# A change to a kernel

A Trainium2 kernel in Tile for eight cores. Each change is traced through the code before it is run; then its result is given, and at the end why.

## The inputs

From the reference program:

~~~python
kernel_name = 'mk_sandwich_d2_jaxref_r8_98d689'
~~~

The reference program's inputs, by name, type and shape, before any split over the cores:

~~~text
L0_attn_batch: bfloat16 [16, 512, 128]
L0_attn_W_qkv: bfloat16 [128, 384]
L0_attn_u_qkv: bfloat16 [384]
L0_attn_sigma_qkv: bfloat16 [1]
L0_attn_W_proj: bfloat16 [128, 128]
L0_attn_u_proj: bfloat16 [128]
L0_attn_sigma_proj: bfloat16 [1]
L0_ffn_W_gate: bfloat16 [128, 8]
L0_ffn_W1: bfloat16 [8, 128, 512]
L0_ffn_b1: bfloat16 [8, 512]
L0_ffn_W2: bfloat16 [8, 512, 128]
L0_ffn_b2: bfloat16 [8, 128]
L1_attn_Wq: bfloat16 [128, 128]
L1_attn_bq: bfloat16 [128]
L1_attn_Wk: bfloat16 [128, 128]
L1_attn_bk: bfloat16 [128]
L1_attn_Wv: bfloat16 [128, 128]
L1_attn_bv: bfloat16 [128]
L1_attn_Wo: bfloat16 [128, 128]
L1_attn_bo: bfloat16 [128]
L1_attn_pos_emb: bfloat16 [1, 8, 125]
L1_ffn_Win: bfloat16 [128, 64]
L1_ffn_bin_: bfloat16 [64]
L1_ffn_W1: bfloat16 [64, 16]
L1_ffn_b1: bfloat16 [64, 16]
L1_ffn_W2: bfloat16 [64, 16]
L1_ffn_b2: bfloat16 [64]
L1_ffn_Wout: bfloat16 [64, 128]
L1_ffn_bout: bfloat16 [128]
~~~

## The kernel

This version passes the check below. Parts that the changes do not touch are left out, as marked.

~~~python
import contextlib
import re
import numpy as np
import concourse.bass as bass
from concourse import mybir
A = mybir.ActivationFunctionType
O = mybir.AluOpType
X = mybir.AxisListType.X
f32, bf, f16 = mybir.dt.float32, mybir.dt.bfloat16, mybir.dt.float16
PSUM = bass.MemoryType.PSUM
RG = [list(range(8))]
EPS = 1e-5
S8 = 8.0 ** -0.5
SAFE = 80.0
def input_shard_spec():
    return {"L0_attn_batch": (("core_a", "core_b", "hbm"), None, None)}
def _consts():
    p = np.arange(128)
    c = {}
    c["ident"] = np.eye(128)
    col = np.arange(64)
    c["sel"] = ((p[:, None] // 32 == col[None] // 16) & (p[:, None] % 16 == 15 - 2 * (col[None] % 8) - col[None] // 8 % 2)).astype(float)
# ... lines 23 to 39 left out
    ma = (p[:, None] // 32 == np.arange(4)[None]).astype(float)
# ... lines 41 to 66 left out
BETA = {'attn0': -407.6, 'attn1': -619.6, 'attn2': 50.8, 'attn3': 187.7,
    'post0': -348.0, 'post1': -307.6, 'post2': 42.3, 'post3': 366.5, 'moe0': 37.3, 'moe1': 99.2, 'moe2': 5.0, 'moe3': 266.2, 'l10': 65.1, 'l11': -231.9, 'l12': -26.6, 'l13': 2.8, 'ffn0': -291.8, 'ffn1': 17.5, 'ffn2': -236.1, 'ffn3': 68.9, 'first': -206.6, 'prep1': 289.3, 'prep2': 141.4}
class Root:
    def __init__(self, pool, shape, dtype, name, tag=None, bufs=1, psum=False, real=None):
        self.pool, self.shape, self.dtype, self.name, self.tag, self.bufs, self.psum = pool, list(shape), dtype, name, tag, bufs, psum
        self.real = real
        self.acc = []
        self.avail = 0.0
        self.uses = 0
        self.end = 0.0
        self.alloc = real is not None
        self.fill = False
    def get(self):
        if self.real is None:
            self.real = self.pool.tile(self.shape, self.dtype, name=self.name, tag=self.tag or self.name, bufs=self.bufs)
        return self.real
    @property
    def root(self):
        return self
    def __getitem__(self, idx):
        return Lz(self, (), self.shape, None, False)[idx]
class Lz:
    def __init__(self, root, chain, shape, box, bc):
        self.root, self.chain, self.shape, self.box, self.bc = root, chain, list(shape), box, bc
    def _n(self, step, shape, box=None, bc=False):
        return Lz(self.root, self.chain + (step,), shape, box or self.box, self.bc or bc)
    def __getitem__(self, idx):
# ... lines 94 to 105 left out
    def rearrange(self, pat, **sizes):
        return self._n(("rearrange", (pat,), sizes), _shape_rearrange(self.shape, pat, sizes))
    def unsqueeze(self, a):
        s = list(self.shape)
        s.insert(a, 1)
        return self._n(("unsqueeze", (a,), {}), s)
    def to_broadcast(self, shape):
        return self._n(("to_broadcast", (shape,), {}), shape, bc=self.shape[-1] != shape[-1])
    def partition_size(self):
        return self.shape[0]
    def free_size(self):
        n = 1
        for s in self.shape[1:]:
            n *= s
        return n
    def res(self):
        x = self.root.get()
        for m, a, k in self.chain:
            x = getattr(x, m)(*a, **k)
        return x
def _res(x):
    return x.res() if isinstance(x, Lz) else x
def _over(a, b):
    return all(p < s and r < q for (p, q), (r, s) in zip(a, b))
class Gate:
    def __init__(self, root):
        self.root = Gate.Only()
        self.root.acc = [root.acc[-1]]
# ... lines 134 to 137 left out
class Rec:
    XLAT = 0.22
    SLAT = 0.14
    def __init__(self):
        self.ops = []
        self.chunk = 0
        self.after = ()
        self.buf = None
    @contextlib.contextmanager
    def group(self):
        self.buf = []
        yield
        b, self.buf = self.buf, None
        fs = [a[1] for a, _, _ in b]
        def emit():
            for f in fs:
                f()
        ns = sum((a[3] for a, _, _ in b), ())
        self.add([("P", emit, sum(a[2] for a, _, _ in b), ns, sum(a[4] for a, _, _ in b))], [x for _, r, _ in b for x in r], [x for _, _, w in b for x in w])
    def add(self, alts, reads, writes, lat=0.0):
        o = Op()
        o.alts, o.lat, o.chunk, o.succ, o.cp = alts, lat, self.chunk, [], 0.0
        deps = {p for ap in self.after for box, p, w in ap.root.acc if w}
        for ap in reads:
            for box, p, w in ap.root.acc:
                if w and _over(box, ap.box):
                    deps.add(p)
        for ap in writes:
            for box, p, w in ap.root.acc:
                if _over(box, ap.box):
                    deps.add(p)
        o.undo = [(r, list(r.acc)) for r in {id(ap.root): ap.root for ap in list(reads) + list(writes)}.values()]
        for ap in reads:
            ap.root.acc.append((ap.box, len(self.ops), False))
        for ap in writes:
            r = ap.root
            if not (r.acc and len(alts) == 1 and alts[0][0] == "P"):
                r.acc = [t for t in r.acc if not all(a <= p and q <= b for (p, q), (a, b) in zip(t[0], ap.box))]
            r.acc.append((ap.box, len(self.ops), True))
        o.deps = deps
        o.roots = list({id(ap.root): ap.root for ap in list(reads) + list(writes)}.values())
        for r in o.roots:
            r.uses += 1
        o.n = len(self.ops)
        self.ops.append(o)
        return o
    def drop(self):
        o = self.ops.pop()
        for r, acc in o.undo:
            r.acc = acc
            r.uses -= 1
        return o.alts
    def tie(self):
        first, drains = {}, {}
        for o in self.ops:
            for r in o.roots:
                if r.psum and r.tag == "ps":
                    first.setdefault(id(r), (r, o))
                    if o.alts[0][0] != "P":
                        drains.setdefault(id(r), []).extend(x for x in o.roots if x.tag and not x.psum and x is not r)
        for k, (r, o) in first.items():
            for x in drains.get(k, ()):
                if x not in o.roots:
                    o.roots.append(x)
                    x.uses += 1
    def schedule(self, beta, engs, fill=None):
# ... lines 204 to 207 left out
        for o in reversed(ops):
            c = min(a[2] for a in o.alts)
            o.cp = c + o.lat + max((ops[s].cp + (Rec.SLAT if ops[s].alts[0][0] == o.alts[0][0] else Rec.XLAT) for s in o.succ), default=0.0)
        key = {o.n: o.cp + beta.get(o.chunk, 0.0) for o in ops}
        free = {e: 0.0 for e in engs}
        slots = {}
        for o in ops:
            for r in o.roots:
                if r.tag:
                    slots.setdefault((id(r.pool), r.tag), [0.0] * r.bufs)
        for o in ops:
            for r in o.roots:
                if r.tag and r.real is not None and not r.alloc:
                    pass
        pre = set()
        for o in ops:
            for r in o.roots:
                if r.tag and r.real is not None and id(r) not in pre:
                    pre.add(id(r))
                    r.alloc = True
                    slots[(id(r.pool), r.tag)].pop()
        TICK, PH, NEED = 3.4133, 2.02, 3060
        cols = {}
        def pe(t, ns):
            k = int((t + PH) / TICK)
            r = 1950.0 if cols.get(k - 1, 0) >= NEED else 1200.0
            return k, sum(max(n / r + 0.002, 0.027) for n in ns)
        rem_pe = {}
        for o in ops:
            if o.alts[0][0] == "P":
                for r in o.roots:
                    rem_pe[id(r)] = rem_pe.get(id(r), 0) + 1
        live = []
        for o in ops:
            o.left = len(o.deps)
        def mark(o):
            o.ready = {}
            for a in o.alts:
                e = a[0]
                t = max([r.avail for r in o.roots], default=0.0)
                for d in o.deps:
                    p = ops[d]
                    t = max(t, p.end + p.lat + ((0.0 if e == "P" else Rec.SLAT) if p.eng == e else Rec.XLAT))
                o.ready[e] = t
            o.left = -1 if any(r.tag and not r.alloc for r in o.roots) else 0
            return o
        ready = [mark(o) for o in ops if not o.left]
# ... lines 255 to 259 left out
        while ready:
# ... lines 261 to 264 left out
            for e in engs:
                cand = []
                for o in ready:
                    for a in o.alts:
# ... lines 269 to 272 left out
                        if o.left < 0:
                            need = {}
                            for r in o.roots:
                                if not r.alloc and r.tag:
                                    k = (id(r.pool), r.tag)
                                    i = need.get(k, 0)
                                    need[k] = i + 1
                                    sl = slots[k]
                                    if i >= len(sl):
                                        ok = False
                                        break
                                    t = max(t, sl[i])
                        if ok and all(
                            max(t, free[e]) + a[2] <= max(t, free[b[0]]) + b[2] + (0.0 if b[0] != "G" else 0.2) for b in o.alts if b is not a
                        ):
                            cand.append((t, -key[o.n], o.n, a))
                if not cand:
                    continue
                te = max(free[e], min(c[0] for c in cand))
                c = min((c for c in cand if c[0] <= te), key=lambda c: c[1:3])
                if best is None or (te, c[1]) < (best[0], best[1][1]):
                    best = (te, c, e)
            if best is None:
                raise RuntimeError("schedule deadlock: " + str(sorted({(r.name, r.tag) for o in ready for r in o.roots if not r.alloc and r.tag and not slots[(id(r.pool), r.tag)]})))
            te, c, e = best
            if e != "X" and blk and blk[0].t <= te:
                e, te = "X", max(blk[0].t, *(free[k] for k in "PVA"))
                c = (te, 0, blk[0].n, blk[0].alts[0])
            o = ops[c[2]]
            if e == "X":
                blk.clear()
                for k in "PVA":
                    free[k] = te + c[3][2]
            a = c[3]
            d = a[2]
            if e == "P":
                while fill and live and te - free["P"] > 0.11:
                    t = free["P"] = max(free["P"], 0.6)
                    k, fd = pe(t, (128,))
                    if cols.get(k, 0) > NEED + 100:
                        free["P"] = t = min(te, (k + 1) * TICK - PH + 1e-6)
                        continue
                    if t + fd > te:
                        break
                    f = Op()
                    f.start, f.end, f.lat, f.eng, f.n = t, t + fd, 0.0, "F", -1
                    f.emit = lambda r=live[-1]: fill(r)
                    done.append(f)
                    free["P"] = t + fd
                    cols[k] = cols.get(k, 0) + 128
                k, d = pe(te, a[3])
                cols[k] = cols.get(k, 0) + a[4]
                for r in o.roots:
                    rem_pe[id(r)] -= 1
                    if r.fill and r not in live:
                        live.append(r)
                    if r in live and not rem_pe[id(r)]:
                        live.remove(r)
            o.start, o.eng, o.emit = te, e, a[1]
# ... lines 332 to 335 left out
            for r in o.roots:
                if r.tag and not r.alloc:
                    slots[(id(r.pool), r.tag)].pop(0)
                    r.alloc = True
                rem[id(r)] -= 1
                r.end = max(r.end, o.end + o.lat)
                if r.tag and not rem[id(r)]:
                    sl = slots[(id(r.pool), r.tag)]
                    sl.append(r.end + Rec.XLAT)
# ... lines 345 to 352 left out
def _aps(args, kw):
    out, w = [], []
    for i, a in enumerate(args):
        if isinstance(a, Lz):
            (w if i == 0 else out).append(a)
    for k, a in kw.items():
        if isinstance(a, Lz):
            (w if k in ("out", "accum_out") else out).append(a)
    return out, w
def _cost(e, m, reads, writes):
    o = writes[0]
    n = o.free_size()
    ps = any(a.root.psum for a in reads + writes)
    if e == "P":
        n = max([n] + [a.free_size() for a in reads[1:2]]) if m != "transpose" else 128
        w = reads[0].partition_size() / 128
        k = n * w
        n = n / 2 if w in (0.25, 0.5) and m != "transpose" and writes[0].root.psum and reads[0].shape[0] in (32, 64) else n
        return n / 1.6e3 + 0.005, (n,), k
    ptr = len([a for a in reads[1:] if a.free_size() == 1])
    if e == "A":
        return n * 0.000833 + (0.051 if reads[0].root.psum else 0.093) + 0.093 * ptr
    if e == "G":
        return n * {"tensor_tensor": 0.00195, "memset": 0.0003, "tensor_copy": 0.0013}.get(m, 0.00093 if m == "tensor_scalar" else 0.00105) + 0.06 + 0.06 * ptr
    big = any(a.root.dtype == f32 for a in [x for x in reads if x.free_size() > 1] + writes)
    base = 0.065 + 0.067 * ptr
    if m in ("tensor_reduce", "bn_stats", "max", "bn_aggr"):
        n = reads[0].free_size()
        rate = 1.0
    elif m == "reciprocal":
        return n / 120 + 0.01
    elif m == "memset":
        rate = 4.0
    elif m == "tensor_tensor_scan":
        rate = 0.5
    elif m == "scalar_tensor_tensor" or any(a.bc for a in reads):
        rate = 1.0
        base -= 0.067 * ptr
    elif ps:
        rate = 1.0 if big else 2.0
# ... lines 393 to 396 left out
    else:
        rate = 1.0
    return n / rate / 960 + base
class Eng:
    def __init__(self, rec, e, eng):
        self.rec, self.e, self.eng = rec, e, eng
    def __getattr__(self, m):
        def f(*args, **kw):
            reads, writes = _aps(args, kw)
            fn = getattr(self.eng, m)
            emit = lambda: fn(*[_res(a) for a in args], **{k: _res(a) for k, a in kw.items()})
            c = _cost(self.e, m, reads, writes)
            a = (self.e, emit, c) if self.e != "P" else (self.e, emit) + c
            if self.rec.buf is not None:
                self.rec.buf.append((a, reads, writes))
                return
            return self.rec.add([a], reads, writes)
        return f
class Pool:
    def __init__(self, pool, psum=False, eager=False, bufs=1):
        self.pool, self.psum, self.eager, self.bufs = pool, psum, eager, bufs
    def tile(self, shape, dtype, name, tag=None, bufs=None):
        if self.eager:
            if tag:
                r = Root(self.pool, shape, dtype, name, tag, 1, self.psum)
                return r
            return Root(self.pool, shape, dtype, name, None, 1, self.psum, self.pool.tile(shape, dtype, name=name))
        return Root(self.pool, shape, dtype, name, tag or name, bufs or self.bufs, self.psum)
def kernel(tc, ins, outs):
    nc = tc.nc
    rec = Rec()
    V, S, G, T = (Eng(rec, e, x) for e, x in (("V", nc.vector), ("A", nc.scalar), ("G", nc.gpsimd), ("P", nc.tensor)))
    D = nc.sync
# ... lines 430 to 436 left out
    sbp = tc.tile_pool(name="sb", bufs=1)
    sb = Pool(sbp.__enter__(), eager=True)
    wkp = tc.tile_pool(name="wk", bufs=2)
    wk = Pool(wkp.__enter__(), bufs=2)
    psp = tc.tile_pool(name="ps", bufs=1, space=PSUM)
    pp = Pool(psp.__enter__(), psum=True)
    xs = [sb.tile([128, 2, 128], bf, name=f"xs{i}") for i in range(4)]
    xin = ins["L0_attn_batch"].rearrange("b (i p) d -> i p b d", p=128)
    dma_t = [0.0]
    def ld(t, src):
        D.dma_start(out=t.res(), in_=src)
        n = 1
        for k in t.shape:
            n *= k
        dma_t[0] += max(0.36, 2 * n / 190e3)
        t.root.avail = dma_t[0] + 2.1
    ld(xs[0][:], xin[0])
    wqkv = sb.tile([128, 384], bf, name="wqkv")
    ld(wqkv[:], ins["L0_attn_W_qkv"][:, :])
    uq = sb.tile([128, 384], bf, name="uq")
    ld(uq[:], ins["L0_attn_u_qkv"][:].unsqueeze(0).to_broadcast([128, 384]))
    c16 = sb.tile([128, nid], f16, name="c16")
    ld(c16[:], c16d[:, :])
    c32 = sb.tile([128, 24], f32, name="c32")
    ld(c32[:], c32d[:, :])
    sg2 = sb.tile([128, 2], bf, name="sg2")
# ... lines 463 to 465 left out
    wp = sb.tile([128, 128], bf, name="wp")
    ld(wp[:], ins["L0_attn_W_proj"][:, :])
    up = sb.tile([128, 128], bf, name="up")
    ld(up[:], ins["L0_attn_u_proj"][:].unsqueeze(0).to_broadcast([128, 128]))
    ld(sg2[:, 1:2], ins["L0_attn_sigma_proj"][:].unsqueeze(0).to_broadcast([128, 1]))
    wg = sb.tile([128, 8], bf, name="wg")
    ld(wg[:], ins["L0_ffn_W_gate"][:, :])
    b2 = sb.tile([8, 128], bf, name="b2")
    ld(b2[:], ins["L0_ffn_b2"][:, :])
    w1 = sb.tile([128, 8, 512], bf, name="w1")
    w1l = sb.tile([128, 8, 512], bf, name="w1l", tag="big")
    w1x = sb.tile([128, 8, 512], f16, name="w1x")
    w2 = sb.tile([128, 8, 4, 128], bf, name="w2")
# ... lines 479 to 482 left out
    w1q = sb.tile([128, 3, 128], bf, name="w1q")
    bqk = sb.tile([128, 3], bf, name="bqk")
# ... lines 485 to 487 left out
    pe = sb.tile([128, 17], bf, name="pe")
    ld(pe[:], ins["L1_attn_pos_emb"][:, :, 0:17].to_broadcast([16, 8, 17]))
    wo = sb.tile([128, 128], bf, name="wo")
    ld(wo[:], ins["L1_attn_Wo"][:, :])
    bo = sb.tile([128, 128], bf, name="bo")
    ld(bo[:], ins["L1_attn_bo"][:].unsqueeze(0).to_broadcast([128, 128]))
    win = sb.tile([128, 2, 64], bf, name="win")
    ld(win[:, 0], ins["L1_ffn_Win"][:, :])
    ld(win[:, 1], ins["L1_ffn_Win"][127:128, :].to_broadcast([128, 64]))
    fr = sb.tile([64, 2, 16], bf, name="fr")
    ld(fr[:, 0], ins["L1_ffn_b1"][:, :])
    ld(fr[:, 1], ins["L1_ffn_W1"][:, :])
    fbn = sb.tile([64, 1], bf, name="fbn")
    ld(fbn[:], ins["L1_ffn_bin_"][:].unsqueeze(1))
    b2c = sb.tile([64, 1], bf, name="b2c")
    ld(b2c[:], ins["L1_ffn_b2"][:].unsqueeze(1))
    wout = sb.tile([64, 128], bf, name="wout")
    ld(wout[:], ins["L1_ffn_Wout"][:, :])
    bout = sb.tile([128, 128], bf, name="bout")
# ... lines 507 to 509 left out
    ident, sel, perm, seg, hb, wsel = (cc16(k) for k in ("ident", "sel", "perm", "seg", "hb", "wsel"))
    m4, m8, ma, mv4, me2, mh2 = c32[:, 0:4], c32[:, 4:12], c32[:, 12:16], c32[:, 16:20], c32[:, 20:22], c32[:, 22:24]
    nb = sb.tile([128, 16], f32, name="nb")
    for n in range(16):
        G.memset(nb[:, n : n + 1], -float(n))
    epst = sb.tile([128, 1], f32, name="epst")
    V.memset(epst[:], EPS)
    zero = sb.tile([128, 512], bf, name="zero")
    V.memset(zero[:], 0.0)
    one = sb.tile([1, 128], f16, name="one")
    V.memset(one[:], 1.0)
    o16 = sb.tile([16, 128], f16, name="o16")
    V.memset(o16[:], 1.0)
    gsm = sb.tile([128, 2], f32, name="gsm")
    xo1s = [sb.tile([128, 256], f16, name=f"xo1{i}") for i in range(2)]
    for t in xo1s:
        G.memset(t[:], 1.0)
    def wt(name, dt=f32, n=512):
        return pp.tile([128, n], dt, name=name, tag="ps", bufs=4)
    def acc(name, shape, tag):
        return pp.tile(shape, f32, name=name, tag="acc", bufs=2)
    def sct(name, shape, tag="sc"):
        return pp.tile(shape, f32, name=name, tag="ps", bufs=4)
    def mmx(out, l, r, start=True, stop=True, **k):
        T.matmul(out, l, r, start=start, stop=stop, skip_group_check=True, **k)
    def both(*fs):
        alts = []
        for f in fs[:-1]:
            f()
            alts += rec.drop()
        fs[-1]()
        rec.ops[-1].alts = alts + rec.ops[-1].alts
    def scaled(o, x, m, engs="VGA"):
        f = {
            "V": lambda: V.tensor_scalar(o, x, m, 1.0, O.mult, O.mult),
            "G": lambda: G.tensor_scalar(o, x, m, 1.0, O.mult, O.mult),
            "A": lambda: S.mul(o, x, m),
        }
        both(*[f[e] for e in engs])
    def relu(o, ps):
        both(lambda: S.activation(o, ps, A.Relu), lambda: V.tensor_scalar(o, ps, 0.0, None, O.max))
    def copy(o, ps):
        both(lambda: S.copy(o, ps), lambda: V.tensor_copy(o, ps))
    def after(*aps):
        rec.after = aps
    def zstart(ps_ap, *aps):
        after(*aps)
        mmx(ps_ap, zero[:, 0:128], zero[:, 0 : ps_ap.free_size()], stop=False)
        after()
    def rstd(var_ap, tag):
        l = wk.tile([128, 2], f32, name="lnv", tag="lnv" + tag)
        S.activation(l[:], var_ap, A.Ln, bias=epst[:])
        r = wk.tile([128, 2], f32, name="rst", tag="rst" + tag)
        S.activation(r[:], l[:], A.Exp, scale=-0.5)
        return r
    def ln_stats(srcs, tag):
        st = wk.tile([128, 2, 6], f32, name="st", tag="st" + tag)
        mv = wk.tile([128, 2, 2], f32, name="mv", tag="mv" + tag)
        for i in range(2):
            V.bn_stats(st[:, i], srcs[i])
            V.bn_aggr(mv[:, i], st[:, i])
        return mv, rstd(mv[:, :, 1], tag)
    def ln_apply(dst, srcs, tag):
        mv, r = ln_stats(srcs, tag)
        nm = wk.tile([128, 2], f32, name="nm", tag="nm" + tag)
        V.scalar_tensor_tensor(nm[:], mv[:, :, 0], -1.0, r[:], O.mult, O.mult)
        for i in range(2):
            both(
                lambda: S.activation(dst[:, i], srcs[i], A.Identity, bias=nm[:, i : i + 1], scale=r[:, i : i + 1]),
                lambda: V.tensor_scalar(dst[:, i], srcs[i], r[:, i : i + 1], nm[:, i : i + 1], O.mult, O.add),
            )
    def ln_residual(dst, ys, xsrc, tag, centered=True):
        mv, r = ln_stats(ys, tag)
        if not centered:
            nm = wk.tile([128, 2], f32, name="nm", tag="nm" + tag)
            V.scalar_tensor_tensor(nm[:], mv[:, :, 0], -1.0, r[:], O.mult, O.mult)
        for i in range(2):
            x = xsrc[i]
            if not centered:
                xm = wk.tile([128, 128], f32, name="xm", tag="xm" + tag, bufs=2)
                V.tensor_scalar(xm[:], x, nm[:, i : i + 1], None, O.add)
                x = xm[:]
            V.scalar_tensor_tensor(dst[:, i], ys[i], r[:, i : i + 1], x, O.mult, O.add)
    def center(dst, src, n=128):
        mu = wk.tile([128, 1], f32, name="mu", tag="mu")
        p = src.partition_size()
        V.tensor_reduce(mu[0:p], src, X, O.add)
        V.tensor_scalar(mu[0:p], mu[0:p], -1.0 / 128, None, O.mult)
        V.tensor_scalar(dst, src, mu[0:p], None, O.add)
    def transp(src, tag):
        pt = wt("pt", f16, 256)
        with rec.group():
            for j in range(2):
                T.transpose(pt[:, 128 * j : 128 * j + 128], src[:, j], ident)
        return pt
    k4s = sb.tile([128, 4], f32, name="k4s")
    def pre_a(i):
        xn = wk.tile([128, 2, 128], f16, name="xn")
        ln_apply(xn, [xs[i][:, b] for b in range(2)], "a")
        pt = transp(xn, "a")
        xnT = wk.tile([128, 256], f16, name="xnT")
        copy(xnT[:], pt[:])
        return xnT
    qTs, k4t, vat = [], [], []
    scx = sb.tile([128, 1], f32, name="scx")
    sqs = sb.tile([128, 2, 4, 256], bf, name="sqs", tag="sq")
    unsafe = sb.tile([128, 1], mybir.dt.int32, name="unsafe")
    osx = sb.tile([128, 4, 2, 16, 8], f16, name="osx", tag="ox")
    tri = sb.tile([128, 896], bf, name="tri", tag="tri")
    qTa = sb.tile([128, 4, 2, 128], f16, name="qT")
    k4a = sb.tile([128, 4, 4, 256], f16, name="k4")
    vaa = sb.tile([128, 4, 2, 16, 9], f16, name="va")
    def guard():
        G.memset(osx[:], 0.0)
        G.memset(tri[:], 0.0)
        G.affine_select(tri[:], tri[:], [[-1, 896]], O.is_ge, -1e30, base=384, channel_multiplier=1)
        pn = wt("pn")
        with rec.group():
# ... lines 628 to 630 left out
        ET = mybir.EngineType
        nmx = sb.tile([128, 2, 16], f32, name="nmx")
        V.tensor_reduce(nmx[:], pn[:, 0:256].rearrange("p (k g h) -> p k h g", k=2, h=16), X, O.max)
        nmc = sb.tile([128, 2, 16], f16, name="nmc")
        V.tensor_scalar(nmc[:], nmx[:], 60000.0, None, O.min)
        pn2 = wt("pn2", f16, 256)
        with rec.group():
            for k in range(2):
                T.transpose(pn2[0:16, 128 * k : 128 * k + 128], nmc[:, k], ident)
        nh = sb.tile([16, 2], f32, name="nh")
        V.tensor_reduce(nh[:], pn2[0:16, :].rearrange("p (k c) -> p k c", k=2), X, O.max)
        bd = sb.tile([16, 1], f32, name="bd")
        V.tensor_scalar(bd[:], nh[:, 0:1], nh[:, 1:2], scx[0:16], O.mult, O.mult)
        fl = sb.tile([16, 1], f16, name="fl")
# ... lines 645 to 648 left out
        pa, pb = (pp.tile([128, 512], f32, name=n, tag="ac", bufs=2) for n in ("gpa", "gpb"))
        rec.chunk = "guard"
        def again():
            ps, pt = pa.get()[:], pb.get()[:]
            n_ = gsm[:].res()
            sq16 = sqs[:].res().rearrange("p a b c -> p (a b c)").bitcast(f16)
            E, Et, R, TR, OX, ID = sq16[:, 0:512], sq16[:, 512:1024], n_[:, 1:2], tri[:].res(), osx[:].res(), ident.res()
            flag = nc.values_load(unsafe[0:1, 0:1].res(), engines=(ET.PE, ET.DVE, ET.Activation), min_val=0, max_val=16)
            engs = (ET.PE, ET.DVE, ET.Activation)
            qa, ka, va = qTa[:].res(), k4a[:].res(), vaa[:].res()
            with tc.If(flag > 0), tc.tile_critical(sync_engine=ET.DVE):
                sem = tc.alloc_semaphore("again")
                PE, DV, AC = nc.tensor, nc.vector, nc.scalar
                with nc.Fori(0, 4, engines=engs) as i, nc.Fori(0, 2, engines=engs) as b, nc.Fori(0, 4, engines=engs) as m:
                    base = i * (8 * 66) + b * (4 * 66) + m * 66
                    cnt = [0]
                    def step(eng, fs):
                        eng.wait_ge(sem, base + cnt[0])
                        for f in fs:
                            f().then_inc(sem, 1)
                        cnt[0] += len(fs)
# ... lines 670 to 688 left out
    def pre_b(i, xnT):
        pq = wt("pq")
# ... lines 691 to 693 left out
        kT = wk.tile([128, 256], f16, name="kT")
# ... lines 695 to 706 left out
    def attn(i):
# ... lines 708 to 712 left out
        for b in range(2):
            for kb in range(i, -1, -1):
                for half in range(2):
                    P = wk.tile([128, 8, 128], f16, name="P", bufs=5)
# ... lines 717 to 732 left out
        osb = wk.tile([128, 2, 16, 8], f16, name="osb")
        rin = wk.tile([128, 2, 16], f32, name="rin")
# ... lines 735 to 740 left out
    wps = sb.tile([128, 128], f16, name="wps")
    x1s, osbs, osbg, wxs, x2rs, x3s = {}, {}, {}, {}, {}, {}
    def post(i):
# ... lines 744 to 748 left out
        oT = wk.tile([128, 256], f16, name="oT")
        copy(oT[:], pt[:])
        py = wt("py")
# ... lines 752 to 754 left out
        x1 = sb.tile([128, 2, 128], f32, name=f"x1{i}")
# ... lines 756 to 758 left out
        xn = wk.tile([128, 2, 128], f16, name="xn1")
        ln_apply(xn, [x1[:, j] for j in range(2)], "c")
        pt = transp(xn, "c")
        xnT = wk.tile([128, 256], f16, name="xn1T")
# ... lines 763 to 770 left out
        g = wk.tile([128, 2, 8], f32, name="g")
        V.tensor_copy(g[:].rearrange("p a b -> p (a b)"), pg[:, 0:16])
        top = wk.tile([128, 2, 8], f32, name="top")
        for j in range(2):
            V.max(top[:, j], g[:, j])
        msk = wk.tile([128, 2, 8], f32, name="msk")
        V.tensor_tensor(msk[:], g[:], top[:, :, 1:2].to_broadcast([128, 2, 8]), O.is_ge)
        V.tensor_tensor(g[:], g[:], top[:, :, 0:1].to_broadcast([128, 2, 8]), O.subtract)
        e = wk.tile([128, 2, 8], f32, name="e")
        S.activation(e[:], g[:], A.Exp)
        V.tensor_tensor(e[:], e[:], msk[:], O.mult)
        sm = wk.tile([128, 2], f32, name="sm")
        V.tensor_reduce(sm[:], e[:], X, O.add)
        V.reciprocal(sm[:], sm[:])
        w = wk.tile([128, 2, 8], f32, name="w")
        V.scalar_tensor_tensor(w[:], e[:], 0.125, sm[:].unsqueeze(2).to_broadcast([128, 2, 8]), O.mult, O.mult)
        w16 = wk.tile([128, 2, 8], f16, name="w16")
# ... lines 788 to 793 left out
        wT = wk.tile([8, 256], f16, name="wT")
        copy(wT[:], pw[0:8, :])
        xwT = wk.tile([128, 8, 256], f16, name="xwT")
        for e2 in range(4):
# ... lines 798 to 802 left out
            V.tensor_tensor(
                xwT[:, 2 * e2 : 2 * e2 + 2], pr[:].rearrange("p (k c) -> p k c", k=2), xo1[:].unsqueeze(1).to_broadcast([128, 2, 256]), O.mult
            )
            yield
        wxs[i] = wT, xwT
    def moe(i):
# ... lines 809 to 812 left out
        py = pyt[:, 0:2]
        for j in range(2):
            mmx(py[:, j], wT[:, 128 * j : 128 * j + 128], b2[:], start=False, stop=False)
        for e in range(8):
            hT = wk.tile([128, 4, 256], bf, name="hT", bufs=4)
# ... lines 818 to 825 left out
            with rec.group():
                for c in range(4):
                    for j in range(2):
                        mmx(py[:, j], hT[:, c, 128 * j : 128 * j + 128], w2[:, e, c], start=False, stop=(e == 7 and c == 3))
            yield
        x2s = wk.tile([128, 2, 128], bf, name="x2s")
        ln_residual(x2s, [py[:, j] for j in range(2)], [x1s[i][:, j] for j in range(2)], "d", centered=False)
        x2r = sb.tile([128, 2, 128], bf, name=f"x2r{i}")
        def send():
            a, b = x2s[:].res(), x2r[:].res()
            with tc.collective(replica_groups=RG, shared_outs=[b], sems=1) as cc:
                (recv,) = cc.sems
                cc.remote_dma_broadcast_einops(
                    b.rearrange("p j d -> p (j d)"), a.rearrange("p j d -> p (j d)"), remote_sem=recv, rearrange="R (q S) f -> S (R q) f", sizes={"S": 8, "q": 16}
                )
                cc.wait_inc(recv, 16, acquire=[b])
        rec.add([("C", send, 0.5)], [x2s[:]], [x2r[:]], lat=6.0)
        x2rs[i] = x2r
        yield
    def l1(i):
        x2r = x2rs[i]
        xn = wk.tile([128, 2, 128], f16, name="xn3")
# ... lines 848 to 852 left out
        xT = wk.tile([128, 16, 16], f16, name="xn3T")
# ... lines 854 to 857 left out
        xR = wk.tile([128, 16, 2, 16], f16, name="xn3R")
        for hh in range(2):
            both(lambda: G.tensor_copy(xR[:, :, hh], xT[:]), lambda: S.copy(xR[:, :, hh], xT[:]), lambda: V.tensor_copy(xR[:, :, hh], xT[:]))
        rhs = xT[:].rearrange("d s b -> d (s b)")
        pq = sct("pq1", [128, 512], "mh" if i == 2 else "sc")
        mmx(pq[:, 0:256], w1q[:, 0], rhs)
        mmx(pq[:, 256:512], w1q[:, 1], rhs)
        qT = wk.tile([128, 16, 16], f16, name="qT1")
        kh = wk.tile([128, 16, 2, 16], f16, name="kT1")
        S.activation(qT[:].rearrange("d s b -> d (s b)"), pq[:, 0:256], A.Identity, bias=bqf[:, 0:1])
        for hh in range(2):
            S.activation(kh[:, :, hh], pq[:, 256:512].rearrange("d (s b) -> d s b", b=16), A.Identity, bias=bqf[:, 1 + hh : 2 + hh], scale=s8m[:, hh : hh + 1])
        qm = wk.tile([128, 16, 8, 16], f16, name="qm")
        for h in range(8):
            scaled(qm[:, :, h], qT[:], m8[:, h : h + 1])
        yield
        ac = pp.tile([128, 16, 2, 16], f32, name="ac", tag="ac", bufs=2)
        acf = ac[:].rearrange("p s h t -> p (s h t)")
        zstart(acf, qm, kh)
        kn = sct("kn", [128, 512], "mh" if i == 2 else "sc")
        for s4 in range(2):
            with rec.group():
                for s in range(8 * s4, 8 * s4 + 8):
                    l = qm[:, s].rearrange("p h b -> p (h b)")
                    mmx(ac[:, s].rearrange("p h t -> p (h t)"), l, kh[:, s].rearrange("p h t -> p (h t)"), start=False)
        for s4 in range(2):
            with rec.group():
                for s in range(8 * s4, 8 * s4 + 8):
                    l = qm[:, s].rearrange("p h b -> p (h b)")
                    mmx(kn[:, 32 * s : 32 * s + 32], l, pec[:].rearrange("p h n -> p (h n)"))
        ev = wk.tile([128, 512], f32, name="ev")
        S.activation(ev[:], acf, A.Exp, scale=-1.0)
        V.tensor_scalar(ev[:], ev[:], 2.0**60, None, O.min)
        S.activation(ev[:], ev[:], A.Ln, bias=1.0)
        gt = wk.tile([128, 512], f16, name="gt")
        S.activation(gt[:], ev[:], A.Exp, scale=-1.0)
        pos = wk.tile([128, 16, 32], f16, name="pos")
        psn = wk.tile([128, 512], f16, name="psn")
        V.tensor_tensor_scan(psn[:], seg, gt[:], 0.0, O.mult, O.add)
        pv_, ps_ = pos[:].rearrange("p t a -> p a t"), psn[:].rearrange("p (a t) -> p a t", t=16)
        both(lambda: S.copy(pv_, ps_), lambda: V.tensor_copy(pv_, ps_))
        cf = wk.tile([128, 16, 32], f16, name="cf")
        copy(cf[:].rearrange("p n a -> p a n"), kn[:].rearrange("p (a n) -> p a n", n=16))
        for s4 in range(2):
            with rec.group():
                for s in range(8 * s4, 8 * s4 + 8):
                    mmx(ac[:, s].rearrange("p h t -> p (h t)"), qm[:, s].rearrange("p h b -> p (h b)"), pe0[:].rearrange("p h t -> p (h t)"), start=False)
        yield
        pv = sct("pv1", [128, 512], "mh" if i == 2 else "sc")
# ... lines 907 to 910 left out
        pvs = wk.tile([128, 16, 2, 16], f16, name="pvs")
        copy(pvs[:].rearrange("p k h e -> p (k h e)"), pv[:])
        vb = wk.tile([128, 16, 2, 2, 16], f16, name="vb")
        for al in range(2):
            for hh in range(2):
                scaled(vb[:, :, al, hh], pvs[:, :, hh], mv4[:, 2 * al + hh : 2 * al + hh + 1])
        yield
        act = ac[:].rearrange("p s h t -> p t (s h)")
        prs = []
        for n in range(16):
            m = 16 - n
            if n > 2:
                after(prs[n - 3])
            pr = wk.tile([128, 16, 32], f16, name="pr", bufs=8)
            prs.append(pr)
            rl = pos
            if n:
                rl = wk.tile([128, 16, 32], f16, name="rl", bufs=6)
                both(
                    lambda: S.activation(rl[:, n:16], pos[:, n:16], A.Relu, bias=nb[:, n : n + 1]),
                    lambda: V.tensor_scalar(rl[:, n:16], pos[:, n:16], float(n), 0.0, O.subtract, O.max),
                )
                after()
            cb = cf[:, n : n + 1].to_broadcast([128, m, 32])
            both(lambda: G.tensor_tensor(pr[:, n:16], rl[:, n:16], cb, O.mult), lambda: V.tensor_tensor(pr[:, n:16], rl[:, n:16], cb, O.mult))
            mmx(act[:, n:16], ident, pr[:, n:16], start=False, stop=(n == 15))
            yield
        mx = wk.tile([128, 32], f32, name="mx")
        V.tensor_reduce(mx[:], ac[:].rearrange("p s h t -> p (s h) t"), X, O.max)
        df = wk.tile([128, 32, 16], f16, name="df")
        V.tensor_tensor(df[:], ac[:].rearrange("p s h t -> p (s h) t"), mx[:].unsqueeze(2).to_broadcast([128, 32, 16]), O.subtract)
        ex = wk.tile([128, 32, 16], f16, name="ex")
        S.activation(ex[:].rearrange("p a t -> p (a t)"), df[:].rearrange("p a t -> p (a t)"), A.Exp)
        yield
        sm = wt("sm1")
        with rec.group():
            for t in range(16):
                mmx(sm[:, 0:32], ident, ex[:, :, t], start=(t == 0), stop=(t == 15))
        ri = wk.tile([128, 32], f32, name="ri")
        V.reciprocal(ri[:], sm[:, 0:32])
        em = wk.tile([128, 32, 2, 8], f16, name="em")
        for e in range(2):
            scaled(em[:, :, e], ri[:].unsqueeze(2).to_broadcast([128, 32, 8]), me2[:, e : e + 1])
        pt = wt("pat", f16, 512)
        exf = ex[:].rearrange("p a t -> p (a t)")
        with rec.group():
            for g in range(4):
                T.transpose(pt[:, 128 * g : 128 * g + 128], exf[:, 128 * g : 128 * g + 128], ident)
        at = wk.tile([128, 4, 128], f16, name="at")
        copy(at[:].rearrange("p g c -> p (g c)"), pt[:])
# ... lines 961 to 972 left out
        ms = wk.tile([128, 2, 4, 64], f16, name="ms")
        emv = em[:].rearrange("p (g a c) e d -> p a g (c e d)", g=4, a=2)
        for a2 in range(2):
            V.tensor_tensor(ms[:, a2], pms[a2][:, 0:256].rearrange("p (g c) -> p g c", g=4), emv[:, a2], O.mult)
        yield
        po = sct("po", [128, 512], "mh" if i == 2 else "sc")
        with rec.group():
            for g in range(4):
                for a in range(4):
                    mmx(po[32 * a : 32 * a + 32, 64 * g : 64 * g + 64], ms[:, a // 2, g, 32 * (a % 2) : 32 * (a % 2) + 32], sel, tile_position=(0, 32 * a))
        oe = wk.tile([128, 8, 8, 4, 4], f16, name="oe")
        for a in range(4):
            S.mul(oe[:, :, :, :, a].rearrange("p k R g -> p (k R) g"), po[:, 0:256].rearrange("p (g k) -> p k g", g=4), ma[:, a : a + 1])
        py = acc("pyo", [128, 2, 128], "am" if i == 2 else "ao")
        after(oe)
        mmx(py[:].rearrange("p a b -> p (a b)"), one[:], bor[:].rearrange("p a b -> p (a b)"), stop=False)
        after()
        with rec.group():
            for b in range(2):
                for q in range(4):
                    mmx(py[:, b], oe[:, 2 * q + b].rearrange("p R g a -> p (R g a)"), wop[:, q], start=False, stop=(q == 3))
        yield
        x3 = wk.tile([128, 2, 128], f32, name="x3")
# ... lines 996 to 999 left out
    def ffn(i):
        x3 = x3s[i]
        xn = wk.tile([128, 2, 128], f16, name="xn4")
# ... lines 1003 to 1005 left out
        xT = wk.tile([128, 256], f16, name="xn4T")
        copy(xT[:], pt[:])
        yield
        py = acc("pyf", [128, 2, 128], "")
        after(xT)
        mmx(py[:].rearrange("p a b -> p (a b)"), one[:], obr[:].rearrange("p a b -> p (a b)"), stop=False)
        after()
        hf = wk.tile([128, 8, 256], f16, name="hf")
        for k2 in range(4):
# ... lines 1015 to 1020 left out
        with rec.group():
            for k in range(8):
                for j in range(2):
                    mmx(py[:, j], hf[:, k, 128 * j : 128 * j + 128], w2o[:, k], start=False, stop=(k == 7))
        yield
        xo = wk.tile([128, 2, 128], bf, name="xo")
        ln_residual(xo, [py[:, j] for j in range(2)], [x3[:, j] for j in range(2)], "h")
        ga = sb.tile([128, 2, 8, 128], bf, name=f"ga{i}", tag={1: "tri", 2: "ox", 3: "sq"}.get(i))
        def send():
            a, b = xo[:].res(), ga[:].res()
            with tc.collective(replica_groups=RG, shared_outs=[b], sems=1) as cc:
                (recv,) = cc.sems
                cc.remote_dma_broadcast_einops(b, a, remote_sem=recv, repeat="R p b f -> S p b R f")
                cc.wait_inc(recv, 16, acquire=[b])
            for k in range(2):
                D.dma_start(out=out[i, k], in_=b[:, k])
        rec.add([("C", send, 0.5)], [xo[:]], [ga[:]], lat=12.0)
    scr = sb.tile([128, 384], f32, name="scr")
    tq = sb.tile([128, 2], f32, name="tq")
    tqb = sb.tile([128, 2], bf, name="tqb")
    ssq = sb.tile([128, 2], f32, name="ssq")
    rho = sb.tile([128, 2], f32, name="rho")
    sgf = sb.tile([128, 2], f32, name="sgf")
    def spectral(k, w, u, n):
        V.tensor_tensor(scr[:, 0:n], w[:], u[:], O.mult)
        V.tensor_reduce(tq[:, k : k + 1], scr[:, 0:n], X, O.add)
        V.tensor_copy(tqb[:, k : k + 1], tq[:, k : k + 1])
        ps = wt("sp")
        lt = tqb[:, k : k + 1].to_broadcast([128, 128])
        mmx(ps[:, 0:n], lt, w[:])
        mmx(ps[:, n : n + 1], lt, tqb[:, k : k + 1])
        S.activation(scr[:, 0:n], ps[:, 0:n], A.Square, accum_out=ssq[:, k : k + 1])
        V.reciprocal(rho[:, k : k + 1], ssq[:, k : k + 1])
        V.tensor_tensor(rho[:, k : k + 1], rho[:, k : k + 1], ps[:, n : n + 1], O.mult)
        V.tensor_copy(sgf[:, k : k + 1], sg2[:, k : k + 1])
# ... lines 1056 to 1068 left out
    def prep1():
        spectral(1, wp, up, 128)
        lr = sb.tile([128, 2], f32, name="lr")
# ... lines 1072 to 1074 left out
        wpc = sb.tile([128, 128], f32, name="wpc")
# ... lines 1076 to 1081 left out
    def prep2():
        nonlocal win1, w2o, obr, bor, wop, pec, pe0, bqf, s8m
        late = sb.tile([128, 3, 1024], bf, name="late", tag="big")
        w1b = late[:, 0].rearrange("p (a b) -> p a b", b=16)
        w2b = late[0:64, 1].rearrange("p (a b) -> p a b", b=16)
        mmk = late[0:64, 2].rearrange("p (a b) -> p a b", b=16)
        ldl = lambda t, src: rec.add([("D", lambda: D.dma_start(out=t.res(), in_=src), 1.0)], [], [t], lat=10.0)
        ldl(w1b, ins["L1_ffn_W1"][:, :].unsqueeze(0).to_broadcast([128, 64, 16]))
        ldl(w2b, ins["L1_ffn_W2"][:, :].unsqueeze(0).to_broadcast([64, 64, 16]))
        ldl(late[0:64, 2], c17d[0:64, :])
        wln = sb.tile([128, 64], f32, name="wln")
        V.tensor_tensor(wln[:], win[:, 0], win[:, 1], O.subtract)
        win1 = sb.tile([128, 8, 128], f16, name="win1")
        w1v = win1[:].rearrange("p k (m h) -> p (k m) h", h=16)
        G.tensor_tensor(w1v, wln[:].unsqueeze(2).to_broadcast([128, 64, 16]), w1b, O.mult)
        frs = sb.tile([64, 16], f16, name="frs")
        fb32 = sb.tile([64, 1], f32, name="fb32")
        V.tensor_copy(fb32[:], fbn[:])
        V.scalar_tensor_tensor(frs[:], fr[:, 1], fb32[:], fr[:, 0], O.mult, O.add)
        wrow = win1[127:128].rearrange("o k (m h) -> o (k m) h", h=16)
        rec.add([("D", lambda: D.dma_start(out=wrow.res(), in_=frs[:].res()), 0.4)], [frs[:]], [wrow], lat=6.0)
        yield
        wex = sb.tile([64, 64, 16], bf, name="wex")
        G.tensor_tensor(wex[:], w2b, mmk, O.mult)
        yield
        woc = sb.tile([64, 128], bf, name="woc")
        center(woc[:], wout[:])
        w2o = sb.tile([128, 8, 128], f16, name="w2o")
# ... lines 1110 to 1116 left out
        boc = sb.tile([128, 2, 128], f32, name="boc")
        center(boc[:, 0], bout[:])
        center(boc[:, 1], bo[:])
        wocn = sb.tile([128, 128], bf, name="wocn")
        center(wocn[:], wo[:])
        obr = sb.tile([1, 2, 128], f16, name="obr")
        bor = sb.tile([1, 2, 128], f16, name="bor")
        ps = wt("pb")
        mmx(ps[0:1, 0:128], b2c[:], woc[:])
        mmx(ps[0:1, 128:256], bqk[:, 2:3], wocn[:])
        V.tensor_tensor(obr[:, 0], ps[0:1, 0:128], boc[0:1, 0], O.add)
        V.tensor_tensor(bor[:, 0], ps[0:1, 128:256], boc[0:1, 1], O.add)
        V.tensor_copy(obr[:, 1], obr[:, 0])
        V.tensor_copy(bor[:, 1], bor[:, 0])
        wop = sb.tile([128, 4, 128], bf, name="wop")
        ps = wt("wo")
# ... lines 1133 to 1136 left out
        pec = sb.tile([128, 2, 16], f16, name="pec")
        pe32 = sb.tile([128, 17], f32, name="pe32")
        V.tensor_copy(pe32[:], pe[:])
        dif = sb.tile([128, 16], f32, name="dif")
        V.tensor_tensor(dif[:], pe32[:, 1:17], pe32[:, 0:16], O.subtract)
        dd = sb.tile([128, 16], f32, name="dd")
        V.tensor_copy(dd[:, 0:1], dif[:, 0:1])
        V.tensor_tensor(dd[:, 1:16], dif[:, 1:16], dif[:, 0:15], O.subtract)
        pe0 = sb.tile([128, 2, 16], f16, name="pe0")
        bqf = sb.tile([128, 3], f32, name="bqf")
        V.tensor_copy(bqf[:, 0:1], bqk[:, 0:1])
        s8m = sb.tile([128, 2], f32, name="s8m")
        V.tensor_scalar(s8m[:], mh2, S8, None, O.mult)
        for hh in range(2):
            V.tensor_scalar(pec[:, hh], dd[:], mh2[:, hh : hh + 1], None, O.mult)
            V.tensor_scalar(pe0[:, hh], pe[:, 0:1].to_broadcast([128, 16]), mh2[:, hh : hh + 1], None, O.mult)
            V.tensor_scalar(bqf[:, 1 + hh : 2 + hh], bqk[:, 1:2], s8m[:, hh : hh + 1], None, O.mult)
        yield
    win1 = w2o = obr = bor = wop = pec = pe0 = bqf = s8m = None
    def run(g, chunk):
        rec.chunk = chunk
        for _ in g:
            rec.chunk = chunk
    run(first(), "first")
    run(prep1(), "prep1")
# ... lines 1162 to 1170 left out
    def junk(r):
        t = r.get()
        t = t[:, 3] if len(r.shape) == 3 else t[:, 384:512]
        z = zero[:, 0:128].res()
        nc.tensor.matmul(t, z, z, start=False, stop=False, skip_group_check=True)
    order = rec.schedule(BETA, "PVAGCDX", junk)
    print("PREDICTED", max(o.end for o in order))
    for o in order:
        o.alts = None
    ET = mybir.EngineType
    with tc.manual_schedule(engines={ET.PE, ET.DVE, ET.Activation}):
        for o in order:
            for r in o.roots if o.n >= 0 else ():
                r.get()
            o.emit()
    psp.__exit__(None, None, None)
# ... lines 1187 to 1189 left out
~~~

## The check

Each version is built for the chip and then run in the instruction-level simulator with its race detector on. The run must end, and the outputs must be finite and agree with the reference within bounds. A version can fail by a data race, a semaphore race, a deadlock, NaN or inf, wrong values, a read of memory that it has not written, or a refusal by the build. The simulator fills memory that was never written with NaN and refuses most reads of bytes that still belong to an earlier tile. Tile gives a tile its slot at its first write; tiles of one tag take their slots in the order in which the code first writes them, while other ready work may be reordered; a deadlock over slots is found when the kernel is built. The race detector takes semaphore waits and drains, with what follows from them, as order. Queue order serves between TensorE's matmuls and transposes, except in the row-tile case below; on another engine it does not order a compute instruction's write after an earlier compute instruction's read, whatever the distance. It also counts as data races, when nothing orders them, two engines on one PSUM bank and 32-partition quadrant, reads included; two matmuls from different row tiles of one tiling mode into one bank and quadrant; and two Pool instructions in which different Q7 cores both read or both write the same 16 partitions, the cores being counted from each operand's start partition. A wait on an engine's compute instruction covers its earlier compute instructions. Most reads of SBUF or PSUM bytes last written under another tensor's name are refused, padding included.

## Change 1, to the kernel above

~~~diff
--- before.py
+++ after.py
@@ -226,7 +226,7 @@
                     pre.add(id(r))
                     r.alloc = True
                     slots[(id(r.pool), r.tag)].pop()
-        TICK, PH, NEED = 3.4133, 2.02, 3060
+        TICK, PH, NEED = 3.4133, 2.02, 3300
         cols = {}
         def pe(t, ns):
             k = int((t + PH) / TICK)
@@ -309,7 +309,7 @@
                 while fill and live and te - free["P"] > 0.11:
                     t = free["P"] = max(free["P"], 0.6)
                     k, fd = pe(t, (128,))
-                    if cols.get(k, 0) > NEED + 100:
+                    if cols.get(k, 0) > 99999:
                         free["P"] = t = min(te, (k + 1) * TICK - PH + 1e-6)
                         continue
                     if t + fd > te:
@@ -373,9 +373,9 @@
     if e == "A":
         return n * 0.000833 + (0.051 if reads[0].root.psum else 0.093) + 0.093 * ptr
     if e == "G":
-        return n * {"tensor_tensor": 0.00195, "memset": 0.0003, "tensor_copy": 0.0013}.get(m, 0.00093 if m == "tensor_scalar" else 0.00105) + 0.06 + 0.06 * ptr
+        return n * {"tensor_tensor": 0.00195, "scalar_tensor_tensor": 0.00195, "memset": 0.0003, "tensor_copy": 0.0013}.get(m, 0.00093 if m == "tensor_scalar" else 0.00105) + 0.06 + 0.06 * ptr
     big = any(a.root.dtype == f32 for a in [x for x in reads if x.free_size() > 1] + writes)
-    base = 0.065 + 0.067 * ptr
+    base = 0.065 + 0.067 * ptr + (0.06 if m == "scalar_tensor_tensor" and ps else 0.0)
     if m in ("tensor_reduce", "bn_stats", "max", "bn_aggr"):
         n = reads[0].free_size()
         rate = 1.0
@@ -923,16 +923,15 @@
                 after(prs[n - 3])
             pr = wk.tile([128, 16, 32], f16, name="pr", bufs=8)
             prs.append(pr)
-            rl = pos
+            cb = cf[:, n : n + 1].to_broadcast([128, m, 32])
             if n:
-                rl = wk.tile([128, 16, 32], f16, name="rl", bufs=6)
                 both(
-                    lambda: S.activation(rl[:, n:16], pos[:, n:16], A.Relu, bias=nb[:, n : n + 1]),
-                    lambda: V.tensor_scalar(rl[:, n:16], pos[:, n:16], float(n), 0.0, O.subtract, O.max),
+                    lambda: G.scalar_tensor_tensor(pr[:, n:16], pos[:, n:16], float(n), cb, O.max, O.mult),
+                    lambda: V.scalar_tensor_tensor(pr[:, n:16], pos[:, n:16], float(n), cb, O.max, O.mult),
                 )
-                after()
-            cb = cf[:, n : n + 1].to_broadcast([128, m, 32])
-            both(lambda: G.tensor_tensor(pr[:, n:16], rl[:, n:16], cb, O.mult), lambda: V.tensor_tensor(pr[:, n:16], rl[:, n:16], cb, O.mult))
+            else:
+                both(lambda: G.tensor_tensor(pr[:], pos[:], cb, O.mult), lambda: V.tensor_tensor(pr[:], pos[:], cb, O.mult))
+            after()
             mmx(act[:, n:16], ident, pr[:, n:16], start=False, stop=(n == 15))
             yield
         mx = wk.tile([128, 32], f32, name="mx")
@@ -1143,13 +1142,17 @@
         V.tensor_copy(dd[:, 0:1], dif[:, 0:1])
         V.tensor_tensor(dd[:, 1:16], dif[:, 1:16], dif[:, 0:15], O.subtract)
         pe0 = sb.tile([128, 2, 16], f16, name="pe0")
+        ndd = sb.tile([128, 16], f32, name="ndd")
+        V.tensor_tensor(ndd[:], nb[:], dd[:], O.mult)
+        ndc = sb.tile([128, 16], f32, name="ndc")
+        V.tensor_tensor_scan(ndc[:], seg[:, 0:16], ndd[:], 0.0, O.mult, O.add)
         bqf = sb.tile([128, 3], f32, name="bqf")
         V.tensor_copy(bqf[:, 0:1], bqk[:, 0:1])
         s8m = sb.tile([128, 2], f32, name="s8m")
         V.tensor_scalar(s8m[:], mh2, S8, None, O.mult)
         for hh in range(2):
             V.tensor_scalar(pec[:, hh], dd[:], mh2[:, hh : hh + 1], None, O.mult)
-            V.tensor_scalar(pe0[:, hh], pe[:, 0:1].to_broadcast([128, 16]), mh2[:, hh : hh + 1], None, O.mult)
+            V.tensor_scalar(pe0[:, hh], ndc[:], pe32[:, 0:1], mh2[:, hh : hh + 1], O.add, O.mult)
             V.tensor_scalar(bqf[:, 1 + hh : 2 + hh], bqk[:, 1:2], s8m[:, hh : hh + 1], None, O.mult)
         yield
     win1 = w2o = obr = bor = wop = pec = pe0 = bqf = s8m = None
~~~

### Trace

**Step 1. The hunks in order.**
(a) `schedule`: `NEED` goes from 3060 to 3300. Only the modelled PE clock changes.
(b) The filler loop: `> NEED + 100` becomes `> 99999`. This touches how many `junk` matmuls go into fill-marked PSUM tiles.
(c) `_cost`: a GpSimd rate for `scalar_tensor_tensor`, and 0.06 more for a Vector one with PSUM. Only modelled times change.
(d) `l1`: the relu into `rl` and the product become one `scalar_tensor_tensor` of `pos`, `float(n)` and `cb` into `pr`. Tag `rl` (6 slots) goes. `after()` moves.
(e) `prep2`: new `ndd` and `ndc`, both [128,16] f32. `pe0` is built from `ndc`, `pe32[:, 0:1]` and `mh2`. `nb` gains a reader.

**Step 2. Hunks (a) and (c): can modelled time break correctness?**
`pe()` returns a bucket and a duration, and `_cost` gives a float per alternative. They choose order and engine. Dependencies are held in `o.deps`, filled by `add` from overlapping boxes, and the emitted instructions go through Tile, which makes the semaphores. A wrong estimate costs time only.

Could a new order exhaust slots? A tag's slot returns only at `if r.tag and not rem[id(r)]`, after the last user has been placed, and the emission loop follows that order. So an emitted sequence never takes a slot before the old tile's users are emitted. The remaining route is the `RuntimeError("schedule deadlock...")` during the build. The selection lines are partly left out, so that stays a residual risk, not a finding.

**Step 3. Hunk (b): does the filler loop still end?**
With the first branch never taken, each trip computes `fd` from `pe(t, (128,))`, at least 0.027. It breaks at `t + fd > te`, or else sets `free["P"] = t + fd`. The gap shrinks every trip, so the loop ends.

Can extra junk corrupt a sum? `junk` multiplies `zero` by `zero` with `start=False`, so it adds zero where the bit is set. It clears no bits, since among matmuls only a `first_mm` one does that (the Trainium skill, PSUM page). If the bit is clear, it writes zero and sets it. The columns are `t[:, 3]` or `384:512` of a tile in `live`; a tile enters that list only once a PE op on it has been placed, and leaves at its last one. Which roots carry `fill` is not printed. The old code issued the same instruction into the same list under the limit, so more of them brings no new kind of access. The instructions go through Tile, which orders them against readers of the bank. Nothing printed makes this fail.

**Step 4. Hunk (d): arithmetic by trips.**
Old, for t ≥ n: logit += relu(pos−n)·c_n. New: max(pos,n)·c_n = relu(pos−n)·c_n + n·c_n.
- n=0: `else` branch, pos·c_0, as before.
- n=1: rows `1:16`, m=15, surplus 1·c_1 at t=1..15.
- n=8: rows `8:16`, m=8, surplus 8·c_8 at t=8..15.
- n=15: one row, surplus 15·c_15 at t=15, `stop=True`.

At row t the total surplus is Σ_{n≤t} n·c_n. Since `kn` multiplies `qm` by `pec`, and `pec[:, hh]` is `dd` times `mh2`, c_n = q·dd_n for that head half.

**Step 5. Does hunk (e) remove exactly that?**
`nb[:, n]` is −n by the loop `G.memset(nb[:, n : n + 1], -float(n))`. So `ndd[n] = −n·dd[n]`. The scan with mult then add gives state = seg·state + ndd, so `ndc[t] = −Σ_{n≤t} n·dd_n` if `seg[:, 1:16]` is one. The contents of `seg` lie in left-out `_consts` lines. Its printed use is a running sum over `(a t)` blocks of 16, `V.tensor_tensor_scan(psn[:], seg, gt[:], ...)`, which needs ones inside a block and a reset at each block start. Index 0 does not matter here, the initial value being 0.0.

Then `pe0[:, hh] = (ndc + pe[0])·mh2`. The matmul into `ac[:, s]` takes `pe0` as `p h t` and adds q·pe_0 − Σ n·c_n at t. Is the t axis the same? `ac` is `p s h t` and `act` is `p t (s h)`, so row t of `pr` lands on row t. The old `pe0` was constant in t, but its layout [128,2,16] already matched `h t`. The terms cancel exactly in real arithmetic.

**Step 6. Rounding.**
`pe0` is now f16 with values up to about 15 differences of the embedding. `pr` in f16 carries up to 16·c_n, where before it carried up to (16−n)·c_n. Is that a large loss? The f16 step is about 2^-11 relative, and the sum is in fp32 PSUM. The new errors are a small multiple of those that `pos`, `cf` and the old `pr` carried, and a softmax plus a residual follow. With embeddings of order one the logit error is around hundredths. The printed lines do not give the bounds. The weakening is real but modest.

**Step 7. Operand legality.**
The new Vector form reads `pos` and `cb` in SBUF with an fp32 immediate and writes SBUF. The GpSimd form has the same operands and no PSUM, so the ban on GpSimd in PSUM is not touched. Whether the GpSimd builder accepts `scalar_tensor_tensor` the Trainium skill does not say; this is a residual build risk. `tensor_scalar` for `pe0` takes two pointer scalars, `pe32` and `mh2`, both f32. The Vector page's equal-dtype rule holds, which the bf16 `pe` column would have broken.

All start at partition 0, so quadrant hangs and differing Q7 cores do not arise.

**Step 8. Ordering and first writes.**
`ndd` reads `nb` (16 memsets, boxes recorded by `add`) and `dd` (written in two parts just above). `ndc` reads `ndd` and `seg`, which is loaded by DMA. `pe32` is written by the copy above. Each is written under its own name before its reader. `nb`'s GpSimd writes against the Vector read get a Tile semaphore.

**Step 9. `after` and slots.**
For n=3, `after(prs[0])` sets the edge and the product now takes it. `after()` clears it before `mmx`, for n=0 too. `prs` still has its Root. `pr` has 8 slots, each freed by its own matmul into the already held `ac`, so there is no circular wait. `pos` is read through n=15 as before, within its 2 slots. `both` calls the lambdas at once, so `cb`, `n` and `pr` are the current ones. Space falls by 6×1024 bytes and grows by 128 bytes per partition.

**Step 10. Weighing.**
No certain fault was found. The residual risks rank as the GpSimd form or a rearranged schedule at build, then f16 cancellation. The riskiest new access is `pe0` carrying the correction, closed by `V.tensor_tensor_scan(ndc[:], seg[:, 0:16], ndd[:], 0.0, O.mult, O.add)`. The forecast is a pass.

Verdict before the run: it passes the check (chance of passing: 80 in 100).

### Result

The version was refused by the build.

~~~text
ValueError: I-3303: Engine Pool is invalid for TensorScalarPtr instruction. Must be DVE. A scalar_tensor_tensor runs only on the Vector engine (DVE), and the compiler refuses the program. Use nc.vector.scalar_tensor_tensor
~~~

## Trying a fix

Step 7 left this open as a build risk. I-3303 names TensorScalarPtr on Pool: the lambda `G.scalar_tensor_tensor(pr[:, n:16], ...)`, emitted whenever the scheduler picks "G". No other printed line uses that form; the repair keeps the fused product for `n` of 1 to 15, on Vector alone.

~~~diff
--- before.py
+++ after.py
@@ -926,8 +926,5 @@
             cb = cf[:, n : n + 1].to_broadcast([128, m, 32])
             if n:
-                both(
-                    lambda: G.scalar_tensor_tensor(pr[:, n:16], pos[:, n:16], float(n), cb, O.max, O.mult),
-                    lambda: V.scalar_tensor_tensor(pr[:, n:16], pos[:, n:16], float(n), cb, O.max, O.mult),
-                )
+                V.scalar_tensor_tensor(pr[:, n:16], pos[:, n:16], float(n), cb, O.max, O.mult)
             else:
                 both(lambda: G.tensor_tensor(pr[:], pos[:], cb, O.mult), lambda: V.tensor_tensor(pr[:], pos[:], cb, O.mult))
~~~

With one alternative, the fused product can only be emitted on Vector, so the refusal goes. `pr`, its 8 slots, the `after` edge and the algebra stay the same, and no tile is added. The schedule changes, so a slot deadlock at build is possible. The f16 cancellation through `pe0`, never yet run, is the other risk. Both look smaller than the chance of a pass. Chance of passing: 79 in 100.

The patched version passed the check.

The patched version passed, so it built, and the fused product, the `pe0` correction and the new order met the bounds on this check; it was not run on a chip. The patch cures the fault. It gives up the GpSimd alternative for `n` of 1 to 15. No printed line now uses the `"scalar_tensor_tensor"` entry in the `e == "G"` rates. No run tested a hunk alone.

## Why change 1 failed

The deciding rule comes from the message: a `scalar_tensor_tensor` runs only on the Vector engine, and an immediate in place of a pointer does not change that. Before the change the same product was a `tensor_tensor`, which GpSimd may run, and the printed `scalar_tensor_tensor` lines all went through `V`. `both` leaves the choice of engine to `schedule`, whose printed lines do not ask whether an engine accepts the instruction.

On a chip. The build refuses this version, so no program exists and nothing reaches a chip.

The trace in hindsight. Step 7 reached the deciding place and left it as "a residual build risk". Step 10 put the GpSimd form at the head of the residual risks, beside a rearranged schedule, yet called `pe0` the riskiest new access and forecast a pass.

Step 2's "A wrong estimate costs time only" was too strong. By its own account the estimates choose the engine, and an alternative that is illegal on the chosen engine stops the build.

Two printed signs weighed against the GpSimd form: every other printed `scalar_tensor_tensor` goes through `V`, and the GpSimd rates had no entry for it until this change. They gave a warning rather than proof, since the message's rule was not in the code.

The refused build ran none of the junk matmuls of step 3 and nothing of steps 5 and 6. The patched version keeps the filler hunk and the `pe0` correction and passed, so the pass bears out their forecast for this check's inputs and bounds. It does not measure the rounding error that step 6 estimated.

To carry over. When a change offers an existing Vector instruction to GpSimd as a scheduler alternative, check that this very instruction is allowed on that engine, because the scheduler may choose it. If the kernel issues `scalar_tensor_tensor` only on Vector, an unconfirmed GpSimd form should weigh heavily.
